# Two-layer edge-filtered graph network with windowed gathers, sorted scatters, layer norm

A Trainium2 kernel in raw Bass, and a series of changes to it. Each change is traced through the code, then its result is given.

The edges are cut into 403 tiles of 1024, and each tile is handled in windows of `WIN` destination nodes whose number is read from `nwin` at run time. Layer 0 gathers rows of `x`, sums them per window with one-hot matmuls, computes each tile's hidden filter rows into `hid_d`, and plans row numbers for a later sort of the messages. Layer 1 reloads those rows, forms filters and messages, scatters the messages into `sorted_d`, and from tile 103 on loads sorted blocks back and sums them in turns of three. SP, PE, ACT, Pool and DVE run separate streams. Counting semaphores order them, many started with a credit, so that a wait value names the exact earlier job whose buffer is free or filled.

## The inputs

The reference program's inputs, by name, type and shape:

~~~text
x: float32 [12500, 128]
src: int32 [412500]
dst: int32 [412500]
edge_attr_50: float32 [412500, 50]
edge_weight: float32 [412500]
L0_gnn_W1: float32 [128, 128]
L0_gnn_b1: float32 [128]
L0_gnn_W2: float32 [128, 128]
L0_gnn_b2: float32 [128]
L1_gnn_lin1_w: float32 [128, 128]
L1_gnn_nn_w1: float32 [128, 50]
L1_gnn_nn_b1: float32 [128]
L1_gnn_nn_w2: float32 [128, 128]
L1_gnn_nn_b2: float32 [128]
L1_gnn_lin2_w: float32 [128, 128]
L1_gnn_lin2_b: float32 [128]
~~~

## The kernel

This version passes the check below. Parts that the changes do not touch are left out, as marked.

~~~python
from contextlib import ExitStack
import concourse.bass as bass
from concourse import mybir
D = 128
P = 128
N = 12500
E = 412500
GAUSS = 50
UNIT = 512
G = UNIT // P
UNITS = -(-N // UNIT)
NPAD = UNITS * UNIT
SUB = 8
HALF = SUB // 2
HE = HALF * P
TE = SUB * P
T = -(-E // TE)
EPAD = T * TE
NGRP = -(-T // P)
WIN = 42
KEEP = 3 * WIN
MAXJOBS = T * (-(-N // WIN))
LN_EPS = 1e-5
CREDIT = 4
CUTOFF = 10.0
PI = 3.141592653589793
MAGIC = 1.5 * 2.0 ** 23
NB = NPAD // P
RW = 132
BLOCK = 512
PARTS = 4
PT = -(-T // PARTS)
PART_COLS = PT * SUB
TURN = 3
SLOTS = TURN * PT
PART_ROWS = SLOTS * BLOCK
TABLES = 2
TABLE_PARTS = PARTS // TABLES
TABLE_TILES = TABLE_PARTS * PT
TABROWS = TABLE_PARTS * PART_ROWS
BEHIND = 2
SUMMING = T - PT - BEHIND
PAIRS = NB + SUB
PLAN_STEPS = 9
assert PT * TE // BLOCK + NB < SLOTS and NB < PT
def edge_network_kernel(nc, x_rows, x_cols, src_cols, dst_cols, w_cols, dst_rows,
                        attr_cols, W1, b1, W2, b2, lin1T, nn1T, nn2T, nnb2, lin2T, lin2b, out):
    f32, i32, i16, bf16 = mybir.dt.float32, mybir.dt.int32, mybir.dt.int16, mybir.dt.bfloat16
    ALU = mybir.AluOpType
    ACT = mybir.ActivationFunctionType
    AX = mybir.AxisListType
    ds = bass.ds
    ctx = ExitStack()
    with ctx:
        def sb(name, shape, dt):
            return ctx.enter_context(nc.sbuf_tensor(name, shape, dt))
        def sem(name):
            return ctx.enter_context(nc.semaphore(name))
        dst16 = nc.dram_tensor("dst16", [T, TE], i16, kind="Internal").ap()
        base_d = nc.dram_tensor("base_d", [NGRP * P, 1], i32, kind="Internal").ap()
        nwin_d = nc.dram_tensor("nwin_d", [NGRP * P, 1], i32, kind="Internal").ap()
        hid_d = nc.dram_tensor("hidden", [T + 1, 2, P, HE], f32, kind="Internal").ap()
        x1_d = nc.dram_tensor("x1_d", [NPAD, D], f32, kind="Internal").ap()
        h1_parts = nc.dram_tensor("h1_parts", [NPAD, 3 * D], bf16, kind="Internal").ap()
        spare = nc.dram_tensor("spare", [32, 16], f32, kind="Internal").ap()
        sorted_d = [nc.dram_tensor(f"sorted_messages{k}", [TABROWS + TE, RW], f32, kind="Internal").ap() for k in range(TABLES)]
# ... lines 67 to 88 left out
        spare_rows = sb("spare_rows", [P, SUB], f32)
        half_pi = sb("half_pi", [P, 1], f32)
        eps = sb("eps", [P, 1], f32)
        ones3 = sb("ones3", [P, P], bf16)
        bias3 = {n: sb(f"bias3_{n}", [P, HE], bf16) for n in ("b2", "nnb2", "lin2b")}
        zero = sb("zero", [P, 4 * RW], f32)
        zero16 = sb("zero16", [P, P], bf16)
        ends = sb("ends", [P, PARTS * PT], i32)
        tail = sb("tail", [P, 1], i32)
        slot_node = sb("slot_node", [P, PARTS * SLOTS], i32)
        slot_row = sb("slot_row", [P, PARTS * SLOTS], i32)
        w_sb = {n: sb(f"w_{n}", [P, D], f32) for n in ("W1", "W2", "lin1T", "nn2T", "lin2T")}
        nn1 = sb("nn1", [P, D], f32)
        b1c = sb("b1c", [P, 1], f32)
        bank = [ctx.enter_context(nc.psum_tensor(f"bank{i}", [P, 512], f32)) for i in range(8)]
        aggT = sb("aggT", [D, NPAD + P], f32)
        x_loaded = sem("x_loaded")
        gathered = [sem(f"gathered{s}") for s in range(SUB)]
        landed = [sem(f"landed{h}") for h in range(2)]
        with ExitStack() as c0:
            def sb0(name, shape, dt):
                return c0.enter_context(nc.sbuf_tensor(name, shape, dt))
# ... lines 111 to 128 left out
            COLS = T * SUB
# ... lines 130 to 134 left out
            with nc.Block() as block:
                @block.sync
                def _(sp):
                    for i in range(NGRP):
                        sp.dma_start(rows_i[0:g[i], i, :], dst_rows[P * i:P * i + g[i], :]).then_inc(dst_in[i], 16)
                    sp.dma_start(wgt[:, :], w_cols).then_inc(w_in, 16)
                    sp.wait_ge(s_win, 1)
                    sp.dma_start(base_d[:, :].rearrange("(i p) o -> p i o", p=P), least[:, :].rearrange("p (i o) -> p i o", o=1), allow_slow_non_contiguous=True).then_inc(win_st, 16)
                    sp.dma_start(nwin_d[:, :].rearrange("(i p) o -> p i o", p=P), most[:, :].rearrange("p (i o) -> p i o", o=1), allow_slow_non_contiguous=True).then_inc(win_st, 16)
                    sp.wait_ge(win_st, 32)
                    sp.dma_start(base[:, 0:T], base_d[0:T, :].rearrange("t o -> o t").broadcast_to([P, T])).then_inc(s_tab, 16)
                    sp.dma_start(nwin[:, 0:T], nwin_d[0:T, :].rearrange("t o -> o t").broadcast_to([P, T])).then_inc(s_tab, 16)
                    for i in range(NGRP):
                        sp.wait_ge(dst_half, i + 1)
                        sp.dma_start(dst16[P * i:P * i + g[i], :], rows_h[0:g[i], i, :]).then_inc(s_st, 16)
                    sp.wait_ge(s_st, 16 * NGRP)
                    sp.wait_ge(s_tab, 32)
                @block.scalar
                def _(act):
# ... lines 154 to 170 left out
                    act.wait_ge(turns_done, 3)
                    nc.scalar.activation(turned, turned, ACT.Abs).then_inc(env_steps, 1)
                    act.wait_ge(env_steps, 1)
                    nc.scalar.activation(turned, turned, ACT.Sin, bias=half_pi[:, 0:1], scale=-PI / (2 * CUTOFF)).then_inc(env_steps, 1)
# ... lines 175 to 223 left out
                        for k in range(3):
                            pool.dma_start(bias3[n][k:k + 1, :], bpart[0:1, k, i, :, :].rearrange("o a d -> o (a d)")).then_inc(s_b3, 16)
                    pool.wait_ge(s_b3, 16 * 9)
                    for s in range(SUB):
                        pool.wait_ge(gathered[s], 16)
                @block.vector
                def _(dve):
                    dve.memset(least[:, :], 0).then_inc(cleared, 1)
                    dve.memset(most[:, :], 0).then_inc(cleared, 1)
                    dve.wait_ge(cleared, 2)
                    dve.wait_ge(s_brow, 48)
                    hi, mid, lo = (bpart[0:1, k, :, 0, :] for k in range(3))
                    dve.tensor_copy(hi, brow[:, :, :]).then_inc(s_split, 1)
                    dve.wait_ge(s_split, 1)
                    dve.tensor_tensor(brest[:, 0, :, :], brow[:, :, :], hi, ALU.subtract).then_inc(s_split, 1)
                    dve.wait_ge(s_split, 2)
                    dve.tensor_copy(mid, brest[:, 0, :, :]).then_inc(s_split, 1)
                    dve.wait_ge(s_split, 3)
                    dve.tensor_tensor(lo, brest[:, 0, :, :], mid, ALU.subtract).then_inc(s_split, 1)
# ... lines 243 to 252 left out
                    dve.wait_ge(s_dv, 2 * NGRP + 1)
                    dve.tensor_scalar(span_f[:, :], most[:, :], (WIN - 1) / 2, 1.0 / WIN, ALU.subtract, ALU.mult).then_inc(s_dv, 1)
                    dve.wait_ge(s_dv, 2 * NGRP + 2)
                    dve.tensor_single_scalar(span_f[:, :], span_f[:, :], MAGIC, ALU.add).then_inc(s_dv, 1)
# ... lines 257 to 275 left out
                    for b in range(NB):
                        dve.wait_ge(counted0, b)
                        count_bucket(dve, counts, bucket16, cols, hits, 0, b).then_inc(counted0, 1)
                    dve.wait_ge(s_tab, 32)
                    dve.tensor_copy(basef[:, :], base[:, 0:T])
        with ExitStack() as c1:
            def sb1(name, shape, dt):
                return c1.enter_context(nc.sbuf_tensor(name, shape, dt))
            with ExitStack() as c2:
                def sb2(name, shape, dt):
                    return c2.enter_context(nc.sbuf_tensor(name, shape, dt))
# ... lines 287 to 315 left out
                parts = [(q, q * PT, min((q + 1) * PT, T)) for q in range(PARTS)]
                def made(k, h):
                    return 2 * k + h + 1
                def taken_up(k, h):
                    return 2 * k + h + 3
                with nc.Block() as block:
                    @block.sync
                    def _(sp):
                        sp.dma_start(aggT[:, 0:NPAD], x_cols).then_inc(x_loaded, 16)
                        for n, v in (("W1", W1), ("W2", W2), ("lin1T", lin1T), ("nn2T", nn2T), ("lin2T", lin2T)):
                            sp.dma_start(w_sb[n][:, :], v).then_inc(weights_in, 16)
                        sp.dma_start(b1c[:, :], b1).then_inc(weights_in, 16)
                        def store_hidden(t, h):
                            wait_apart(sp, hid_set, taken_up(t, h), passed_sp)
                            sp.dma_start(hid_d[ds(t, 1), h, :, :].rearrange("o p e -> (o p) e"), hid[h][:, :]).then_inc(hid_st[h], 16)
                        for h in range(2):
                            prime(sp, spare[16 + h:17 + h, :], hid_st[h], zero)
                        sp.wait_ge(attr_padded, 2)
                        end = sp.alloc_register("sp0_end")
                        for k in range(TABLES):
                            with sp.Fori(k * TABLE_TILES, min((k + 1) * TABLE_TILES, T)) as t:
                                for h in range(2):
                                    wait_apart(sp, z1_set, made(t, h), passed_sp)
                                    sp.dma_start(attr[h][0:GAUSS + 1, :], attr_cols[:, ds(t * TE + h * HE, HE)]).then_inc(attr_in[h], 16)
                                for h in range(2):
                                    store_hidden(t, h)
                                wait_apart(sp, ends_ready, t + 1, passed_sp)
                                sp.reg_load(end, ends[0:1, ds(t, 1)])
                                row = sp.snap(end, min_val=0, max_val=TABROWS - BLOCK)
                                sp.dma_start(sorted_d[k][ds(row, BLOCK), :].rearrange("(p g) d -> p (g d)", p=P), zero[:, :]).then_inc(blocks_cleared, 16)
                        for h in range(2):
                            store_hidden(T, h)
                        for h in range(2):
                            sp.wait_ge(hid_st[h], 16 * (T + 2))
                        sp.wait_ge(blocks_cleared, 16 * T)
                        sp.wait_ge(weights_in, 16 * 6)
                        sp.wait_ge(x_loaded, 16)
                    @block.scalar
                    def _(act):
                        def soft_1(t, h):
                            act.wait_ge(z1_set, made(t, h))
                            act.wait_ge(hid_set, made(t, h))
                            nc.scalar.activation(soft1[h][:, :], bank[2 + h][:, :], ACT.Abs).then_inc(abs1, 1)
                            act.wait_ge(abs1, made(t, h))
                            nc.scalar.activation(soft1[h][:, :], soft1[h][:, :], ACT.Exp, scale=-1.0).then_inc(exp1, 1)
                            act.wait_ge(exp1, made(t, h))
                            nc.scalar.activation(soft1[h][:, :], soft1[h][:, :], ACT.Ln, bias=0.5, scale=0.5).then_inc(ln1, 1)
                        nc.scalar.preload_act_table_set("natural_log_exp_and_others")
# ... lines 364 to 380 left out
                    def _(pool):
                        jobs = TileTable(pool, "pool0", nwin)
                        with pool.Fori(0, T) as t:
                            windows = jobs.windows()
                            with pool.Fori(0, windows):
                                j = jobs.number()
                                for s in range(SUB):
                                    if s == HALF + 1:
                                        jobs.read_ahead(t)
                                    if s % HALF == 0:
                                        pool.wait_ge(gidx_ready[s // HALF], j + 1)
                                    wait_apart(pool, summed, SUB * j + s + 1, passed)
                                    pool.indirect_dma_start(
                                        xg[s][:, :], None, x_rows,
                                        bass.IndirectOffsetOnAxis(ap=gidx[s // HALF][:, s % HALF:s % HALF + 1], axis=0),
                                    ).then_inc(gathered[s], 16)
                                jobs.step()
                    @block.tensor
                    def _(pe):
                        def plan_part(q):
                            pe.wait_ge(bucket_counts, NB + q * PT)
                            nc.tensor.matmul(bank[5][0:NB, 0:1], counts[:, 0:NB], ones[:, 0:1], start=True, stop=True).then_inc(planned, 1)
                            pe.wait_ge(plan, PLAN_STEPS * q + 3)
# ... lines 404 to 406 left out
                            pe.wait_ge(plan, PLAN_STEPS * q + 5)
                            nc.tensor.matmul(bank[4][:, 0:SLOTS], ones16[0:NB, :], at_or_past[0:NB, :], start=True, stop=True).then_inc(planned, 1)
                        nc.tensor.matmul(bank[0][:, 0:WIN], lower[:, :], zero16[:, 0:WIN], start=True, stop=True).then_inc(summed, SUB)
                        for h in range(2):
                            nc.tensor.matmul(bank[2 + h][:, :], ident[:, :], zero[:, 0:HE], start=True, stop=True).then_inc(z1_set, 1)
                        pe.sem_inc(counted, 1)
                        jobs = TileTable(pe, "pe0", nwin)
# ... lines 414 to 437 left out
                    def _(dve):
# ... lines 439 to 452 left out
                        def hidden(t, h):
                            dve.wait_ge(ln1, made(t, h))
                            dve.wait_ge(hid_st[h], 16 * (t + 1))
                            dve.scalar_tensor_tensor(hid[h][:, :], bank[2 + h][:, :], 0.0, soft1[h][:, :], ALU.max, ALU.add).then_inc(hid_set, 1)
                        def plan_part(q):
                            base_row = q % TABLE_PARTS * PART_ROWS
# ... lines 459 to 478 left out
                            dve.tensor_single_scalar(slot_node[:, at], bank[4][:, 0:SLOTS], float(P), ALU.mult)
                            dve.scalar_tensor_tensor(used[:, :], bank[4][:, 0:SLOTS], NB - 0.5, slot_rows[:, :], ALU.is_lt, ALU.mult).then_inc(plan, 1)
                            dve.wait_ge(plan, PLAN_STEPS * q + 8)
                            dve.tensor_single_scalar(slot_row[:, at], used[:, :], float(base_row), ALU.add).then_inc(plan, 1)
                            dve.wait_ge(plan, PLAN_STEPS * (q + 1))
                        dve.sem_inc(flushed, 1)
# ... lines 485 to 487 left out
                        for q, first, past_last in parts:
                            plan_part(q)
                            with dve.Fori(first, past_last) as t:
# ... lines 491 to 500 left out
                                with dve.Fori(0, windows):
# ... lines 502 to 511 left out
                                    dve.tensor_tensor(onehot[:, :, :], onehot[:, :, :], wide(wgt[:, ds(here, SUB)], WIN),
                                                      ALU.mult).then_inc(onehot_ready, 1)
                                    dve.tensor_single_scalar(rel[:, :], rel[:, :], float(WIN), ALU.subtract).then_inc(rel_set, 1)
                                    dve.reg_mov(last, node)
                                    jobs.read_ahead(t)
# ... lines 517 to 524 left out
                                dve.wait_ge(counted, t + 2)
                                dve.tensor_tensor(seen[:, :], seen[:, :], bank[6][:, 0:NB], ALU.add).then_inc(seen_set, 1)
                                dve.wait_ge(ahead_set, t + 1)
                                dve.tensor_tensor(count[:, :, 0:NB], oha[:, :, :], tall(ahead[:, :], NB), ALU.mult).then_inc(count_set, 1)
                                dve.wait_ge(pair_set, 2 * t + 2)
                                dve.wait_ge(count_set, t + 1)
                                dve.tensor_reduce(rank[:, ds(here, SUB)], count[:, :, :], axis=AX.X, op=ALU.add).then_inc(rank_set, 1)
                                hidden(t, 0)
                                if q + 1 < PARTS:
                                    dve.wait_ge(bucket_counts, NB + t)
                                    count_bucket(dve, counts, bucket16, cols, hits, q + 1, t - first).then_inc(bucket_counts, 1)
                                hidden(t, 1)
                        end = jobs.number()
                        before = dve.snap(last, min_val=0, max_val=NPAD - WIN)
                        dve.wait_ge(summed, SUB * (end + 1))
                        add_window(before, end + 1)
                        for h in range(2):
                            hidden(T, h)
                        dve.tensor_scalar(turns_f[:, 0:1], bank[5][:, 256 + NB - 1:256 + NB], float(TURN * ((PARTS - 1) * PT - SUMMING) + 1), 1.0 / TURN,
# ... lines 544 to 549 left out
        with ExitStack() as c4:
            layer1_edges(nc, sem, lambda n, s, d: c4.enter_context(nc.sbuf_tensor(n, s, d)), dst16, hid_d,
                         h1_parts, sorted_d, dstf, rank, meta, cols, neg_cols, basef, base, nwin, pidx, spare_rows,
                         ones3, landed, bias3, w_sb["nn2T"], bank, aggT, slot_node, slot_row, tail)
        with ExitStack() as c6:
            layer1_nodes(nc, sem, lambda n, s, d: c6.enter_context(nc.sbuf_tensor(n, s, d)), x1_d, aggT, w_sb["lin2T"],
                         bias3, ones3, ident, eps, zero, spare, bank, out)
def done(c, h):
    return 2 * c + h + CREDIT + 1
def freed(c, h):
    return 2 * c + h + CREDIT - 1
class TileTable:
# ... lines 562 to 569 left out
    def windows(self):
        self.engine.reg_mov(self.count, self.next_count)
        if self.base is not None:
            self.engine.reg_mov(self.node, self.next_node)
        return self.engine.snap(self.count, min_val=1, max_val=-(-N // WIN))
    def number(self):
        return self.engine.snap(self.job, min_val=0, max_val=MAXJOBS)
    def first_node(self):
        return self.engine.snap(self.node, min_val=0, max_val=NPAD - WIN)
    def read_ahead(self, t):
        self.engine.reg_load(self.next_count, self.nwin[0:1, bass.ds(t + 1, 1)])
        if self.base is not None:
            self.engine.reg_load(self.next_node, self.base[0:1, bass.ds(t + 1, 1)])
    def step(self):
        self.engine.reg_add(self.job, self.job, 1)
        if self.base is not None:
            self.engine.reg_add(self.node, self.node, WIN)
def count_bucket(dve, counts, bucket16, cols, hits, q, b):
    first, past_last = q * PART_COLS, min((q + 1) * PART_COLS, T * SUB)
    return dve.tensor_scalar(hits[:, 0:past_last - first], bucket16[:, first:past_last], cols[:, bass.ds(b, 1)], 0.0,
                             mybir.AluOpType.is_equal, mybir.AluOpType.add, accum_out=counts[:, bass.ds(b, 1)])
def prime(engine, spare, semaphore, zero):
    engine.dma_start(spare, zero[0:1, 0:16]).then_inc(semaphore, 16)
def wait_apart(engine, semaphore, value, passed):
    engine.wait_ge(semaphore, value)
    engine.sem_inc(passed, 1)
LN_STEPS = 2 + 3 * G
# ... lines 597 to 602 left out
Y_SET, VAR_SET, LN_DONE = 1, 1 + 2 * G, LN_STEPS
# ... lines 604 to 644 left out
def layer0_nodes(nc, sem, sbuf, aggT, x_rows, x1_d, h1_parts, w_sb, b1c, bias3, ones3, ident, eps, zero, spare, bank, landed):
    f32, bf16, i32 = mybir.dt.float32, mybir.dt.bfloat16, mybir.dt.int32
    ALU, ACT = mybir.AluOpType, mybir.ActivationFunctionType
# ... lines 648 to 660 left out
    with nc.Block() as block:
        @block.sync
        def _(sp):
            def load(c, h):
                k = h % 2
                sp.wait_ge(steps, ln_step(c, h - 2, Y_SET))
                sp.dma_start(xr[k][:, :, :], unit_rows(x_rows, c, h)).then_inc(xr_in[k], 16)
            def store_x1(c, h):
                k = h % 2
                sp.wait_ge(steps, ln_step(c, h, LN_DONE))
                sp.dma_start(unit_rows(x1_d, c, h), x1[k][:, :, :]).then_inc(x1_stored[k], 16)
            def store_parts(c, h):
                k = h % 2
                sp.wait_ge(parts_set, done(c, h))
                sp.dma_start(unit_rows(h1_parts, c, h), parts[k][:, :, :, :].rearrange("p g k d -> p g (k d)")).then_inc(parts_stored[k], 16)
            for k in range(2):
                for i, stored in enumerate((x1_stored, parts_stored)):
                    prime(sp, spare[8 + 3 * k + i:9 + 3 * k + i, :], stored[k], zero)
            in_turn(sp, (3, load), (2, store_x1), (0, store_parts))
            for k in range(2):
                for stored in (x1_stored, parts_stored):
                    sp.wait_ge(stored[k], 16 * (1 + (UNITS + 1 - k) // 2))
# ... lines 683 to 717 left out
        def _(act):
            def relu(c, h):
# ... lines 720 to 722 left out
                nc.scalar.activation(hidT[k][:, :, :], bank[k][:, :].rearrange("f (p g) -> f g p", g=G), ACT.Relu,
                                     bias=b1c[:, 0:1]).then_inc(hid, 1)
            def root(c, h):
                k = h % 2
                act.wait_ge(steps, ln_step(c, h, VAR_SET))
                nc.scalar.activation(std[k][:, :], mean_var[k][:, :, 1], ACT.Sqrt, bias=eps[:, 0:1]).then_inc(std_set, 1)
            def take_x1T(c, h):
                k = h % 2
                act.wait_ge(turned, done(c, h))
                act.wait_ge(lin, freed(c, h))
                nc.scalar.activation(x1T[k][:, :], bank[4 + k][:, :], ACT.Copy).then_inc(x1T_set, 1)
            def take_h1(c, h):
                k = h % 2
                act.wait_ge(lin, done(c, h))
                act.wait_ge(rest_set, freed(c, h))
                nc.scalar.activation(h1[k][:, :, :], bank[6 + k][:, :].rearrange("p (g d) -> p g d", g=G),
                                     ACT.Copy).then_inc(h1_set, 1)
                act.wait_ge(parts_stored[k], 16 * (turns(c, h) + 1))
                act.wait_ge(h1_set, done(c, h))
                nc.scalar.activation(parts[k][:, :, 0, :], h1[k][:, :, :], ACT.Copy).then_inc(high_set, 1)
                act.wait_ge(rest_set, done(c, h))
                nc.scalar.activation(parts[k][:, :, 2, :], rest[k][:, :, :], ACT.Copy).then_inc(mid_set, 1)
# ... lines 745 to 753 left out
        def _(pool):
            for h in range(2):
                for k in range(2 * HALF):
                    prime(pool, spare[16 + 8 * h + k:17 + 8 * h + k, :], landed[h], zero)
            for h in range(2):
                pool.wait_ge(landed[h], 16 * 2 * HALF)
        @block.vector
        def _(dve):
# ... lines 762 to 768 left out
            def norm(c, h):
                k = h % 2
                dve.wait_ge(std_set, done(c, h))
                dve.wait_ge(x1_stored[k], 16 * (turns(c, h) + 1))
                wait_apart(dve, turned, freed(c, h), passed)
                layer_norm_rows(dve, steps, passed, c, h, y[k], mean_var[k], std[k], rstd[k], x1[k])
            def second_part(c, h):
                k = h % 2
                dve.wait_ge(high_set, done(c, h))
                dve.wait_ge(parts_set, freed(c, h))
                dve.tensor_tensor(rest[k][:, :, :], h1[k][:, :, :], parts[k][:, :, 0, :], ALU.subtract).then_inc(rest_set, 1)
            def third_part(c, h):
# ... lines 781 to 788 left out
def layer1_edges(nc, sem, sbuf, dst16, hid_d, h1_parts, sorted_d, dstf, rank, meta, cols, neg_cols, basef, base, nwin,
# ... lines 790 to 794 left out
    filt = [sbuf(f"filt{h}", [P, HE], f32) for h in range(2)]
    rows = [sbuf(f"rows{h}", [P, HALF, RW], f32) for h in range(2)]
    sidx = [sbuf(f"sidx{h}", [P, HALF], i32) for h in range(2)]
    dstb, ohT = sbuf("dstb", [P, TE], i16), sbuf("ohT", [P, TE], bf16)
    h1w = sbuf("h1w", [P, D], bf16)
    rel0, lowest = sbuf("rel0", [P, 1], f32), sbuf("lowest", [P, 1], f32)
    off, away, aside = (sbuf(n, [P, SUB], f32) for n in ("off", "away", "aside"))
    block_rows = [sbuf(f"block_rows{u}", [P, HALF, RW], f32) for u in range(TURN)]
    hot = [sbuf(f"hot{u}", [P, HALF, P], f32) for u in range(TURN)]
    sums = [bank[0], bank[1], bank[6]]
    hid_in = [sem(f"hid_in{h}") for h in range(2)]
    dstb_in, h1w_in = sem("dstb_in"), sem("h1w_in")
    z2_set, taken, abs2, exp2, ln2 = (sem(n) for n in ("z2_set", "taken_set", "abs2", "exp2", "ln2"))
    oh_set, filt_set, msg_set, meta_set, sidx_set = (sem(n) for n in ("oh_set", "filt_set", "msg_set", "meta_set", "sidx_set"))
    off_set, rel_set, zeros_set = sem("off_set"), sem("rel1_set"), sem("zeros_set")
    passed, passed_sp = sem("e_passed_pool"), sem("e_passed_sp")
    block_in = [sem(f"block_in{u}") for u in range(TURN)]
    hotD_set, hotA_set, dist_set, summed1, added = (sem(n) for n in ("hotD_set", "hotA_set", "dist_set", "summed1", "added"))
    alone = PT + BEHIND
    most_turns = PARTS * PT - SUMMING - 1
    def room(j):
        return 16 * HALF * (j + 2)
    def tail_turns(engine):
        return engine.value_load(tail[0:1, 0:1], min_val=1, max_val=most_turns)
    with nc.Block() as block:
        @block.sync
        def _(sp):
            jobs = TileTable(sp, "sp1", nwin, base)
            at = [sp.alloc_register(f"sp1_block_row{u}") for u in range(TURN)]
            begun = [sp.alloc_register(f"sp1_begun{k}") for k in range(3)]
            def load_hidden(t):
                sp.reg_mov(begun[2], begun[1])
                sp.reg_mov(begun[1], begun[0])
                sp.reg_mov(begun[0], jobs.job)
                j = jobs.number()
                for h in range(2):
                    wait_apart(sp, z2_set, freed(j, h), passed_sp)
                    sp.dma_start(hid[h][:, :], hid_d[ds(t + 1, 1), h, :, :].rearrange("o p e -> (o p) e")).then_inc(hid_in[h], 16)
            def load_windows(t):
                windows = jobs.windows()
                with sp.Fori(0, windows):
                    j = jobs.number()
                    node = jobs.first_node()
                    wait_apart(sp, oh_set, j + 1, passed_sp)
                    sp.dma_start(dstb[:, :], dst16[ds(t, 1), :].broadcast_to([P, TE])).then_inc(dstb_in, 16)
                    wait_apart(sp, taken, freed(j, 1), passed_sp)
                    for k in range(3):
                        sp.dma_start(h1w[WIN * k:WIN * (k + 1), :], h1_parts[ds(node, WIN), k * D:(k + 1) * D]).then_inc(h1w_in, 16)
                    jobs.read_ahead(t)
                    jobs.step()
            def find_blocks(i):
                for u in range(TURN):
                    sp.reg_load(at[u], slot_row[0:1, ds(i * TURN + u, 1)])
            def load_blocks(i, table):
                for u in range(TURN):
                    row = sp.snap(at[u], min_val=0, max_val=TABROWS - BLOCK)
                    wait_apart(sp, summed1, TURN * i + u + 1, passed_sp)
                    sp.dma_start(block_rows[u][:, :, :].rearrange("p g d -> p (g d)"),
                                 table[ds(row, BLOCK), :].rearrange("(p g) d -> p (g d)", p=P)).then_inc(block_in[u], 16)
            for k in range(3):
                sp.reg_mov(begun[k], 0)
            sp.wait_ge(zeros_set, 1)
            with sp.Fori(0, alone) as t:
                load_hidden(t)
                load_windows(t)
            for k, past_last in enumerate((alone + TABLE_TILES, T)):
                with sp.Fori(alone + k * TABLE_TILES, past_last) as t:
                    load_hidden(t)
                    find_blocks(t - alone)
                    for h in range(2):
                        wait_apart(sp, landed[h], room(sp.snap(begun[2], min_val=0, max_val=MAXJOBS)), passed_sp)
                    load_blocks(t - alone, sorted_d[k])
                    load_windows(t)
            for h in range(2):
                wait_apart(sp, landed[h], room(jobs.number()), passed_sp)
            with sp.Fori(0, tail_turns(sp) + 1) as k:
                find_blocks(k + SUMMING)
                load_blocks(k + SUMMING, sorted_d[TABLES - 1])
        @block.tensor
        def _(pe):
            jobs = TileTable(pe, "pe1", nwin)
            def second_layer(t, j, h):
                pe.wait_ge(filt_set, freed(j, h))
                nc.tensor.matmul(bank[2 + h][:, :], ones3[:, :], bias3["nnb2"][:, :], start=True, stop=False)
                pe.wait_ge(hid_in[h], 16 * (t + 1))
                for s in range(HALF):
                    ins = nc.tensor.matmul(bank[2 + h][:, s * P:s * P + P], hid[h][:, s * P:s * P + P], nn2T[:, :],
                                           start=False, stop=(s == HALF - 1))
                ins.then_inc(z2_set, 1)
            def take_h1(j, h):
                pe.wait_ge(oh_set, j + 2)
                pe.wait_ge(h1w_in, 48 * (j + 1))
                pe.wait_ge(msg_set, freed(j, h))
                for s in range(HALF):
                    at = h * HE + s * P
                    ins = nc.tensor.matmul(bank[4 + h][:, s * P:s * P + P], ohT[:, at:at + P], h1w[:, :], start=True, stop=True)
                ins.then_inc(taken, 1)
            def windows_of(t):
                windows = jobs.windows()
                with pe.Fori(0, windows):
                    j = jobs.number()
                    second_layer(t, j, 0)
                    second_layer(t, j, 1)
                    jobs.read_ahead(t)
                    take_h1(j, 0)
                    take_h1(j, 1)
                    jobs.step()
            def sum_turn(i):
                for u in range(TURN):
                    pe.wait_ge(added, TURN * i + u + 1)
                    pe.wait_ge(hotD_set, TURN * i + u + 1)
                    pe.wait_ge(hotA_set, TURN * i + u + 1)
                    for s in range(HALF):
                        ins = nc.tensor.matmul(sums[u][:, 0:P], block_rows[u][:, s, 0:D], hot[u][:, s, :],
                                               start=(s == 0), stop=(s == HALF - 1))
                    ins.then_inc(summed1, 1)
            for s in (z2_set, taken):
                pe.sem_inc(s, CREDIT)
            pe.sem_inc(summed1, TURN)
            with pe.Fori(0, alone) as t:
                windows_of(t)
            with pe.Fori(alone, T) as t:
                windows_of(t)
                sum_turn(t - alone)
            with pe.Fori(0, tail_turns(pe)) as k:
                sum_turn(k + SUMMING)
        @block.scalar
        def _(act):
            jobs = TileTable(act, "act1", nwin)
            def softplus_2(j, h):
                act.wait_ge(z2_set, done(j, h))
                act.wait_ge(filt_set, freed(j, h))
                nc.scalar.activation(soft2[h][:, :], bank[2 + h][:, :], ACT.Abs).then_inc(abs2, 1)
                act.wait_ge(abs2, done(j, h))
                nc.scalar.activation(soft2[h][:, :], soft2[h][:, :], ACT.Exp, scale=-1.0).then_inc(exp2, 1)
                act.wait_ge(exp2, done(j, h))
                nc.scalar.activation(soft2[h][:, :], soft2[h][:, :], ACT.Ln, bias=0.5, scale=0.5).then_inc(ln2, 1)
            def put_meta(j, h, here):
                act.wait_ge(landed[h], room(j))
                mine = meta[:, ds(here + h * HALF, HALF), :]
                nc.scalar.activation(rows[h][:, :, D:D + 2], mine, ACT.Copy)
# ... lines 936 to 943 left out
                    jobs.read_ahead(t)
                    softplus_2(j, 1)
                    put_meta(j, 1, here)
                    jobs.step()
            def hot_turn(i):
                for u in range(TURN):
                    act.wait_ge(block_in[u], 16 * (i + 1))
                    act.wait_ge(summed1, TURN * i + u + 1)
                    for k in range(2):
                        nc.scalar.activation(hot[u][:, 2 + k, :], cols[:, :], ACT.Abs,
                                             bias=block_rows[u][:, 2 + k, D:D + 1]).then_inc(dist_set, 1)
                    for k in range(2):
                        act.wait_ge(dist_set, 2 * TURN * i + 2 * u + k + 1)
                        ins = nc.scalar.activation(hot[u][:, 2 + k, :], hot[u][:, 2 + k, :], ACT.Relu,
                                                   bias=block_rows[u][:, 2 + k, D + 1:D + 2], scale=block_rows[u][:, 2 + k, D + 2:D + 3])
                    ins.then_inc(hotA_set, 1)
            nc.scalar.preload_act_table_set("natural_log_exp_and_others")
            for s in (abs2, exp2, ln2, meta_set):
                act.sem_inc(s, CREDIT)
            with act.Fori(0, alone) as t:
                windows_of(t)
            hot_turn(0)
            with act.Fori(alone, T) as t:
# ... lines 967 to 971 left out
        def _(pool):
            jobs = TileTable(pool, "pool1", nwin)
            def scatter(j, h, table):
                pool.wait_ge(sidx_set, done(j, h))
                pool.wait_ge(meta_set, done(j, h))
                for s in range(HALF):
                    if s == 0:
                        wait_apart(pool, msg_set, done(j, h), passed)
                    else:
                        pool.sem_inc(passed, 1)
                    pool.indirect_dma_start(table, bass.IndirectOffsetOnAxis(ap=sidx[h][:, s:s + 1], axis=0),
                                            rows[h][:, s, :], None).then_inc(landed[h], 16)
            for k in range(TABLES):
                with pool.Fori(k * TABLE_TILES, min((k + 1) * TABLE_TILES, T)) as t:
                    windows = jobs.windows()
                    with pool.Fori(0, windows):
                        j = jobs.number()
                        scatter(j, 0, sorted_d[k])
                        jobs.read_ahead(t)
                        scatter(j, 1, sorted_d[k])
                        jobs.step()
            for h in range(2):
                pool.wait_ge(landed[h], room(jobs.number()))
        @block.vector
        def _(dve):
            jobs = TileTable(dve, "dve1", nwin)
            nodes = [dve.alloc_register(f"dve1_node{u}") for u in range(TURN)]
            def one_hot(j):
                dve.wait_ge(dstb_in, 16 * (j + 1))
                dve.wait_ge(taken, freed(j, 1))
                dve.tensor_single_scalar(ohT[:, :], dstb[:, :], rel0[:, 0:1], ALU.is_equal).then_inc(oh_set, 1)
            def find_rows(j, here):
# ... lines 1004 to 1007 left out
                dve.wait_ge(off_set, 4 * j + 3)
                dve.scalar_tensor_tensor(aside[:, :], off[:, :], WIN * WIN / 4, away[:, :], ALU.is_gt, ALU.mult).then_inc(off_set, 1)
            def message(j, h, here):
                dve.wait_ge(ln2, done(j, h))
                dve.wait_ge(msg_set, freed(j, h))
                dve.scalar_tensor_tensor(filt[h][:, :], bank[2 + h][:, :], 0.0, soft2[h][:, :], ALU.max, ALU.add).then_inc(filt_set, 1)
                dve.wait_ge(off_set, 4 * j + 4)
                dve.wait_ge(landed[h], room(j))
                dve.tensor_tensor(sidx[h][:, :], rank[:, ds(here + h * HALF, HALF)], aside[:, h * HALF:(h + 1) * HALF],
                                  ALU.subtract).then_inc(sidx_set, 1)
# ... lines 1018 to 1021 left out
            def windows_of(t):
# ... lines 1023 to 1028 left out
                with dve.Fori(0, windows):
# ... lines 1030 to 1036 left out
                    dve.tensor_single_scalar(lowest[:, :], lowest[:, :], float(WIN), ALU.add)
                    dve.tensor_single_scalar(rel0[:, :], rel0[:, :], float(WIN), ALU.add).then_inc(rel_set, 1)
                    jobs.step()
            def hot_block(i, u):
# ... lines 1041 to 1072 left out
def layer1_nodes(nc, sem, sbuf, x1_d, aggT, lin2T, bias3, ones3, ident, eps, zero, spare, bank, out):
    f32 = mybir.dt.float32
    ALU, ACT = mybir.AluOpType, mybir.ActivationFunctionType
# ... lines 1076 to 1087 left out
        def _(sp):
            def load_x1(c, h):
                k = h % 2
                sp.wait_ge(steps, ln_step(c, h - 2, Y_SET))
                sp.dma_start(x1[k][:, :, :], node_rows(x1_d, c, h)).then_inc(x1_in[k], 16)
            in_turn(sp, (1, load_x1))
        @block.tensor
        def _(pe):
            def linear(u):
                k = u % 2
                pe.wait_ge(steps, ln_step(0, u - 2, Y_SET))
                nc.tensor.matmul(bank[2 + k][:, :], ones3[:, :], bias3["lin2b"][:, :], start=True, stop=False)
                for g in range(G):
                    at = u * UNIT + g * P
                    ins = nc.tensor.matmul(bank[2 + k][:, g * P:g * P + P], aggT[:, at:at + P], lin2T[:, :],
                                           start=False, stop=(g == G - 1))
                ins.then_inc(lin, 1)
            pe.sem_inc(lin, CREDIT)
            for u in range(UNITS):
                linear(u)
        @block.scalar
        def _(act):
            def root(c, h):
                k = h % 2
                act.wait_ge(steps, ln_step(c, h, VAR_SET))
                nc.scalar.activation(std[k][:, :], mean_var[k][:, :, 1], ACT.Sqrt, bias=eps[:, 0:1]).then_inc(std_set, 1)
            def norm(c, h):
                k = h % 2
                act.wait_ge(steps, ln_step(c, h, LN_DONE))
                wait_apart(act, stored[k], 16 * (c + h // 2 + 1), passed_act)
                for g in range(G):
                    nc.scalar.activation(o[k][:, g, :], y[k][:, g, :], ACT.Identity,
                                         bias=shift[k][:, g:g + 1], scale=rstd[k][:, g:g + 1]).then_inc(o_set, 1)
            act.sem_inc(std_set, CREDIT)
            act.sem_inc(o_set, 2 * G)
            in_turn(act, (0, root), (0, norm))
        @block.gpsimd
        def _(pool):
            def store(c, h):
                k = h % 2
                pool.wait_ge(o_set, rows_done(c, h))
                pool.dma_start(node_rows(out, c, h), o[k][:, :, :]).then_inc(stored[k], 16)
            for k in range(2):
                prime(pool, spare[24 + k:25 + k, :], stored[k], zero)
            in_turn(pool, (0, store))
            for k in range(2):
                pool.wait_ge(stored[k], 16 * (1 + (UNITS + 1 - k) // 2))
        @block.vector
        def _(dve):
            def residual(c, h):
                k = h % 2
                dve.wait_ge(o_set, rows_freed(c, h))
                dve.wait_ge(lin, done(c, h))
                dve.wait_ge(x1_in[k], 16 * (c + h // 2 + 1))
                dve.tensor_tensor(y[k][:, :, :], bank[2 + k][:, :].rearrange("p (g d) -> p g d", g=G),
                                  x1[k][:, :, :], ALU.add).then_inc(steps, 1)
                layer_norm_stats(dve, steps, passed, c, h, y[k], stats[k], mean_var[k])
            def factors(c, h):
                k = h % 2
                dve.wait_ge(std_set, done(c, h))
                wait_apart(dve, o_set, rows_freed(c, h), passed)
                layer_norm_factors(dve, steps, passed, c, h, mean_var[k], std[k], rstd[k], shift[k])
            dve.sem_inc(steps, 2 * LN_STEPS)
            in_turn(dve, (0, residual), (0, factors))
_OUTS = [((NPAD, D), "float32")]
def kernel(x, src, dst, edge_attr_50, edge_weight, L0_gnn_W1, L0_gnn_b1, L0_gnn_W2, L0_gnn_b2,
# ... lines 1154 to 1180 left out
    args = {n: nc.dram_tensor(n, a.shape, mybir.dt.from_np(a.dtype), kind="ExternalInput").ap() for n, a in ins.items()}
    out = nc.dram_tensor("out", (NPAD, D), mybir.dt.float32, kind="ExternalOutput").ap()
# ... lines 1183 to 1186 left out
~~~

## The check

Each version is built for the chip and then run in the instruction-level simulator with its race detector on. The run must end, and the outputs must be finite and agree with the reference within bounds. A version can fail by a data race (a PSUM bank conflict among them), a semaphore race, a deadlock, NaN or inf, wrong values, a read of memory that it has not written, or a refusal by the build. The simulator fills memory that was never written with NaN and refuses most reads of bytes that still belong to an earlier tile.

## Change 1, to the kernel above

This one passes the check and is taken as given; some later changes start from it.

~~~diff
--- before.py
+++ after.py
@@ -531,7 +531,6 @@
                                 dve.tensor_reduce(rank[:, ds(here, SUB)], count[:, :, :], axis=AX.X, op=ALU.add).then_inc(rank_set, 1)
                                 hidden(t, 0)
                                 if q + 1 < PARTS:
-                                    dve.wait_ge(bucket_counts, NB + t)
                                     count_bucket(dve, counts, bucket16, cols, hits, q + 1, t - first).then_inc(bucket_counts, 1)
                                 hidden(t, 1)
                         end = jobs.number()
@@ -822,19 +821,17 @@
             jobs = TileTable(sp, "sp1", nwin, base)
             at = [sp.alloc_register(f"sp1_block_row{u}") for u in range(TURN)]
             begun = [sp.alloc_register(f"sp1_begun{k}") for k in range(3)]
-            def load_hidden(t):
+            def loads(t):
                 sp.reg_mov(begun[2], begun[1])
                 sp.reg_mov(begun[1], begun[0])
                 sp.reg_mov(begun[0], jobs.job)
-                j = jobs.number()
-                for h in range(2):
-                    wait_apart(sp, z2_set, freed(j, h), passed_sp)
-                    sp.dma_start(hid[h][:, :], hid_d[ds(t + 1, 1), h, :, :].rearrange("o p e -> (o p) e")).then_inc(hid_in[h], 16)
-            def load_windows(t):
                 windows = jobs.windows()
                 with sp.Fori(0, windows):
                     j = jobs.number()
                     node = jobs.first_node()
+                    for h in range(2):
+                        wait_apart(sp, z2_set, freed(j, h), passed_sp)
+                        sp.dma_start(hid[h][:, :], hid_d[ds(t + 1, 1), h, :, :].rearrange("o p e -> (o p) e")).then_inc(hid_in[h], 16)
                     wait_apart(sp, oh_set, j + 1, passed_sp)
                     sp.dma_start(dstb[:, :], dst16[ds(t, 1), :].broadcast_to([P, TE])).then_inc(dstb_in, 16)
                     wait_apart(sp, taken, freed(j, 1), passed_sp)
@@ -855,16 +852,14 @@
                 sp.reg_mov(begun[k], 0)
             sp.wait_ge(zeros_set, 1)
             with sp.Fori(0, alone) as t:
-                load_hidden(t)
-                load_windows(t)
+                loads(t)
             for k, past_last in enumerate((alone + TABLE_TILES, T)):
                 with sp.Fori(alone + k * TABLE_TILES, past_last) as t:
-                    load_hidden(t)
+                    loads(t)
                     find_blocks(t - alone)
                     for h in range(2):
                         wait_apart(sp, landed[h], room(sp.snap(begun[2], min_val=0, max_val=MAXJOBS)), passed_sp)
                     load_blocks(t - alone, sorted_d[k])
-                    load_windows(t)
             for h in range(2):
                 wait_apart(sp, landed[h], room(jobs.number()), passed_sp)
             with sp.Fori(0, tail_turns(sp) + 1) as k:
@@ -873,10 +868,10 @@
         @block.tensor
         def _(pe):
             jobs = TileTable(pe, "pe1", nwin)
-            def second_layer(t, j, h):
+            def second_layer(j, h):
                 pe.wait_ge(filt_set, freed(j, h))
                 nc.tensor.matmul(bank[2 + h][:, :], ones3[:, :], bias3["nnb2"][:, :], start=True, stop=False)
-                pe.wait_ge(hid_in[h], 16 * (t + 1))
+                pe.wait_ge(hid_in[h], 16 * (j + 1))
                 for s in range(HALF):
                     ins = nc.tensor.matmul(bank[2 + h][:, s * P:s * P + P], hid[h][:, s * P:s * P + P], nn2T[:, :],
                                            start=False, stop=(s == HALF - 1))
@@ -893,8 +888,8 @@
                 windows = jobs.windows()
                 with pe.Fori(0, windows):
                     j = jobs.number()
-                    second_layer(t, j, 0)
-                    second_layer(t, j, 1)
+                    second_layer(j, 0)
+                    second_layer(j, 1)
                     jobs.read_ahead(t)
                     take_h1(j, 0)
                     take_h1(j, 1)
~~~

## Change 2, to the kernel above

~~~diff
--- before.py
+++ after.py
@@ -17,7 +17,7 @@
 T = -(-E // TE)
 EPAD = T * TE
 NGRP = -(-T // P)
-WIN = 42
+WIN = 21
 KEEP = 3 * WIN
 MAXJOBS = T * (-(-N // WIN))
 LN_EPS = 1e-5
@@ -835,6 +835,9 @@
                 with sp.Fori(0, windows):
                     j = jobs.number()
                     node = jobs.first_node()
+                    for h in range(2):
+                        wait_apart(sp, z2_set, freed(j, h), passed_sp)
+                        sp.dma_start(hid[h][:, :], hid_d[ds(t + 1, 1), h, :, :].rearrange("o p e -> (o p) e")).then_inc(hid_in[h], 16)
                     wait_apart(sp, oh_set, j + 1, passed_sp)
                     sp.dma_start(dstb[:, :], dst16[ds(t, 1), :].broadcast_to([P, TE])).then_inc(dstb_in, 16)
                     wait_apart(sp, taken, freed(j, 1), passed_sp)
~~~

The change halves `WIN` to 21 and adds a load of both `hid` halves to every window in `load_windows`, while `load_hidden` still loads them once per tile. Two things are to be checked: whether `hid_in[h]` at `16 * (t + 1)` means every load into the `hid[h]` that `second_layer` reads has landed, and whether `h1w` partitions from the new `KEEP` upward hold defined values.

`load_hidden(0)` takes `j = 0` and awaits `z2_set` at `freed(0, h)`, which is 3 and 4. PE's `pe.sem_inc(s, CREDIT)` supplies 4 without a matmul, so both loads go out. `load_windows(0)` reads the same `jobs.job`, which only `jobs.step()` moves, so its new wait has the same value and is met already. SP sends a second load into `hid[0]` without having awaited the first one's 16 on `hid_in[0]`. The Trainium skill's page "DMA: Bandwidth & Descriptors" orders two DMAs by the completion count alone, not by their queue. The two writes of `hid[0]` race.

The count is wrong too. A tile of one window adds 32, so `second_layer` in tile 1, awaiting `16 * (t + 1)` = 32, is let through by tile 0's loads. That comes after the first pair of writes.

The three `h1w` loads fill partitions 0 to 62, and the rest keep what stood there at `zeros_set`. Those loads follow the racing ones in SP's stream, so the race is met before them.

Verdict: it fails with a data race.

Result: the version failed with a data race.

~~~text
RaceCondition: Single-core race (core 0)
WRITE(e_hid0) without proper synchronization with prior op WRITE(e_hid0) that updates hid_in0 to 16, but this WRITE only waited on hid_in0 >= 0. Both are SDMA packets (numbered per (queue, engine) ring, over the whole run, in the order their producers registered them): prior is packets on HWDGE queue of SP (qSPDynamicHW) engines 0,1,2,3,4,5,6,7,8,9,10,11,12,13,14,15 (#2118 on engine 0); current is packets on HWDGE queue of SP (qSPDynamicHW) engines 0,1,2,3,4,5,6,7,8,9,10,11,12,13,14,15 (#2120 on engine 0): same ring (engine 0), but no packet from #2118 up to (not including) #2120 carries DMB o [cut]
[cut]
~~~

## Change 3, on top of change 1

~~~diff
--- before.py
+++ after.py
@@ -531,6 +531,7 @@
                                 dve.tensor_reduce(rank[:, ds(here, SUB)], count[:, :, :], axis=AX.X, op=ALU.add).then_inc(rank_set, 1)
                                 hidden(t, 0)
                                 if q + 1 < PARTS:
+                                    dve.wait_ge(bucket_counts, NB + t)
                                     count_bucket(dve, counts, bucket16, cols, hits, q + 1, t - first).then_inc(bucket_counts, 1)
                                 hidden(t, 1)
                         end = jobs.number()
@@ -800,6 +801,7 @@
     off, away, aside = (sbuf(n, [P, SUB], f32) for n in ("off", "away", "aside"))
     block_rows = [sbuf(f"block_rows{u}", [P, HALF, RW], f32) for u in range(TURN)]
     hot = [sbuf(f"hot{u}", [P, HALF, P], f32) for u in range(TURN)]
+    dist = [sbuf(f"dist{k}", [P, P], f32) for k in range(2)]
     sums = [bank[0], bank[1], bank[6]]
     hid_in = [sem(f"hid_in{h}") for h in range(2)]
     dstb_in, h1w_in = sem("dstb_in"), sem("h1w_in")
@@ -945,11 +947,11 @@
                     act.wait_ge(block_in[u], 16 * (i + 1))
                     act.wait_ge(summed1, TURN * i + u + 1)
                     for k in range(2):
-                        nc.scalar.activation(hot[u][:, 2 + k, :], cols[:, :], ACT.Abs,
+                        nc.scalar.activation(dist[k][:, :], cols[:, :], ACT.Abs,
                                              bias=block_rows[u][:, 2 + k, D:D + 1]).then_inc(dist_set, 1)
                     for k in range(2):
                         act.wait_ge(dist_set, 2 * TURN * i + 2 * u + k + 1)
-                        ins = nc.scalar.activation(hot[u][:, 2 + k, :], hot[u][:, 2 + k, :], ACT.Relu,
+                        ins = nc.scalar.activation(hot[u][:, 2 + k, :], dist[k][:, :], ACT.Relu,
                                                    bias=block_rows[u][:, 2 + k, D + 1:D + 2], scale=block_rows[u][:, 2 + k, D + 2:D + 3])
                     ins.then_inc(hotA_set, 1)
             nc.scalar.preload_act_table_set("natural_log_exp_and_others")
~~~

The change restores the `bucket_counts` wait before `count_bucket` and makes `hot_turn` write its Abs results to two new buffers, `dist`, from which the Relu fills `hot[u]`. Two things are to be checked: whether each Relu has read `dist[k]` before the next block's Abs overwrites it, and whether `dist_set` at the awaited count means that the matching Abs has written `dist[k]`.

For each `u`, `hot_turn` issues two Abs into `dist[0]` and `dist[1]`, then two Relus that read them. The Abs of the next block writes `dist[0]` after awaiting only `block_in` and `summed1`. In turn 0, block 1, the `summed1` value is 2, and `pe.sem_inc(summed1, TURN)` has already put 3 there; `block_in[1]` comes from SP's load. Neither reports block 0's Relu. The latest of its own completions that ACT has awaited is `dist_set` at 2, block 0's second Abs, which precedes both Relus. The new write of `dist[0]` is therefore unordered against the Relu's read of it.

By the Trainium skill's ScalarE page neighbouring ACTIVATEs overlap by about 93 ns, and the Relu on `dist[1]`, longer than that, stands between. By that timing a chip is unlikely to be harmed, but the check requires a semaphore.

`dist_set` stands at 6i + 2u + k before Abs `k` of block `u` and at one more after it, which is the awaited value. That place holds, as does `bucket_counts`, which DVE's own earlier calls raise.

Verdict: it fails with a data race.

Result: the version failed with a data race.

~~~text
RaceCondition: Single-core race (core 0)
WRITE(dist0) without proper synchronization with prior op READ(dist0) which is Activation instruction #4454, but this WRITE is only synchronized with Activation instructions through #4453.
Prior Instruction I-3172 : ACT Activation wait:S[dist_set]>=1 out=[dt.float32@hot0_set+256:[[512, 128], [1, 128]]] in=[dt.float32@dist0_set:[[128, 128], [1, 128]], dt.float32@block_rows0_set+393:[[528, 128], [1, 1]], dt.float32@block_rows0_set+394:[[528, 128], [1, 1]], 0] func=ActivationFunctionType.Relu 
Current Instruction I-3177 : ACT Activation wait:S[summed1]>=2 out=[dt.float32@dist0_set:[[128, 128], [1, 128]]] in=[dt.float32@cols_set:[[128, 128], [1, 128]], dt.float32@block_rows1_set+392:[[528, 128], [1, 1]], 1, 0] func=ActivationFunctionType.Abs  update:S[dist_set]++1
~~~

## Change 4, on top of change 1

~~~diff
--- before.py
+++ after.py
@@ -531,6 +531,7 @@
                                 dve.tensor_reduce(rank[:, ds(here, SUB)], count[:, :, :], axis=AX.X, op=ALU.add).then_inc(rank_set, 1)
                                 hidden(t, 0)
                                 if q + 1 < PARTS:
+                                    dve.wait_ge(bucket_counts, NB + t)
                                     count_bucket(dve, counts, bucket16, cols, hits, q + 1, t - first).then_inc(bucket_counts, 1)
                                 hidden(t, 1)
                         end = jobs.number()
@@ -845,7 +846,7 @@
             def load_blocks(i, table):
                 for u in range(TURN):
                     row = sp.snap(at[u], min_val=0, max_val=TABROWS - BLOCK)
-                    wait_apart(sp, summed1, TURN * i + u + 1, passed_sp)
+                    sp.wait_ge(summed1, TURN * i + u + 1)
                     sp.dma_start(block_rows[u][:, :, :].rearrange("p g d -> p (g d)"),
                                  table[ds(row, BLOCK), :].rearrange("(p g) d -> p (g d)", p=P)).then_inc(block_in[u], 16)
             for k in range(3):
@@ -858,10 +859,10 @@
                     loads(t)
                     find_blocks(t - alone)
                     for h in range(2):
-                        wait_apart(sp, landed[h], room(sp.snap(begun[2], min_val=0, max_val=MAXJOBS)), passed_sp)
+                        sp.wait_ge(landed[h], room(sp.snap(begun[2], min_val=0, max_val=MAXJOBS)))
                     load_blocks(t - alone, sorted_d[k])
             for h in range(2):
-                wait_apart(sp, landed[h], room(jobs.number()), passed_sp)
+                sp.wait_ge(landed[h], room(jobs.number()))
             with sp.Fori(0, tail_turns(sp) + 1) as k:
                 find_blocks(k + SUMMING)
                 load_blocks(k + SUMMING, sorted_d[TABLES - 1])
~~~

The change restores the `bucket_counts` wait before `count_bucket` and turns the `wait_apart` calls on `summed1` and `landed` in layer 1's sync stream into plain `wait_ge` calls, without the `passed_sp` increment. Two things are to be checked: whether each load into `block_rows[u]` is still held by both `landed` waits and its `summed1` wait, and whether nothing depends on the dropped `passed_sp` increments.

A plain `wait_ge` is the first line of `wait_apart`, and the values are unchanged, so SP still passes `landed[0]`, `landed[1]` and `summed1` before each load. `room(j)` is 64 * (j + 2): the primes put 8 * 16 = 128 on each `landed[h]`, and every job adds 4 * 16 = 64. `room` of `begun[2]` thus stands for all jobs before tile t - 2. `summed1` starts at 3 and gains 3 a turn, so `TURN * i + u + 1` is reached once turn i - 1 has summed block `u`. Those matmuls had themselves awaited `hotD_set` and `hotA_set`. Each load is held by all three.

`wait_apart` increments its last argument only after its wait has passed, so the increment holds back nothing in SP's stream. Layer 1's sync, tensor and gpsimd streams are printed whole, and `passed_sp` occurs there only as that argument. Consecutive plain waits already stand in `sum_turn`, on `added`, `hotD_set` and `hotA_set`. The restored wait at `NB + t` is met by the t calls of `count_bucket` issued before it.

Verdict: it passes the check.

Result: the version passed the check.

## Change 5, to the kernel above

This one passes the check and is taken as given; a later change starts from it.

~~~diff
--- before.py
+++ after.py
@@ -17,7 +17,7 @@
 T = -(-E // TE)
 EPAD = T * TE
 NGRP = -(-T // P)
-WIN = 42
+WIN = 21
 KEEP = 3 * WIN
 MAXJOBS = T * (-(-N // WIN))
 LN_EPS = 1e-5
~~~

## Change 6, on top of change 5

~~~diff
--- before.py
+++ after.py
@@ -864,7 +864,6 @@
                     for h in range(2):
                         wait_apart(sp, landed[h], room(sp.snap(begun[2], min_val=0, max_val=MAXJOBS)), passed_sp)
                     load_blocks(t - alone, sorted_d[k])
-                    load_windows(t)
             for h in range(2):
                 wait_apart(sp, landed[h], room(jobs.number()), passed_sp)
             with sp.Fori(0, tail_turns(sp) + 1) as k:
~~~

The change removes the `load_windows(t)` call from the sync engine's loop over tiles from `alone` onward, leaving `load_hidden`, `find_blocks` and `load_blocks` there. Two things are to be checked: whether `dstb_in` and `h1w_in` still reach the counts that `one_hot` and `take_h1` await for those tiles, and whether the sync engine's `jobs.job` stays in step with the other engines' job numbers.

Every window of tiles 0 to 102 adds 16 to `dstb_in` and 48 to `h1w_in`. Let J be the first job of tile 103. The counts now stay at 16 * J and 48 * J, while `one_hot(J)` awaits `16 * (j + 1)` and `take_h1` awaits `48 * (j + 1)`. Both would wait for ever. PE's `second_layer` for job J comes before `take_h1` and needs neither.

SP's `jobs.step()` stood in `load_windows`, so its `jobs.job` stays at J. `load_hidden(103)` awaits `z2_set` at `freed(J, h)` = 2J + h + 3, reached when job J - 1's matmuls end, and loads `hid[h]`. PE then reads it for job J. SP passes `landed` for jobs before tile 101 and `summed1` at 1, 2 and 3, which the credit of 3 supplies. `load_hidden(104)` awaits the same `freed(J, h)`, already met, and overwrites `hid[0]` with no order behind job J's read.

This race is met first, because SP reaches it without anything from tile 103's `one_hot` or `take_h1`; the starved waits only park DVE and PE.

Verdict: it fails with a data race.

Result: the version failed with a data race.

~~~text
RaceCondition: Single-core race (core 0)
WRITE(e_hid0) without proper synchronization with prior op READ(e_hid0) which is PE instruction #12168, but this WRITE is only synchronized with PE instructions through #12158. The current op is SDMA packets on HWDGE queue of SP (qSPDynamicHW) engines 0,1,2,3,4,5,6,7,8,9,10,11,12,13,14,15 (#3153 on engine 0).
Prior Instruction I-2856 :  PE Matmult wait:S[hid_in0]>=R[PE_tmp_2853] out=[dt.float32@bank2_set:[[512, 128], [1, 128]]] in=[dt.float32@w_nn2T_set:[[128, 128], [1, 128]], dt.float32@e_hid0_set:[[512, 128], [1, 128]]] start_tensor_calc=False stop_tensor_calc=False tile_size=(128, 128) tile_position=(0, 0) 
[cut]
~~~

## Change 7, on top of change 1

~~~diff
--- before.py
+++ after.py
@@ -531,6 +531,7 @@
                                 dve.tensor_reduce(rank[:, ds(here, SUB)], count[:, :, :], axis=AX.X, op=ALU.add).then_inc(rank_set, 1)
                                 hidden(t, 0)
                                 if q + 1 < PARTS:
+                                    dve.wait_ge(bucket_counts, NB + t)
                                     count_bucket(dve, counts, bucket16, cols, hits, q + 1, t - first).then_inc(bucket_counts, 1)
                                 hidden(t, 1)
                         end = jobs.number()
~~~

The change puts back the `bucket_counts` wait at `NB + t` before layer 0's per-tile `count_bucket`, keeping the per-window `hid` loads. Two things are to be checked: whether `bucket_counts` can reach `NB + t` before tile `t`'s own `count_bucket` runs, and whether `hid_in[h]` at `16 * (j + 1)` means window `j`'s load of `hid[h]` has landed.

PE's `plan_part(0)` awaits `bucket_counts` at `NB + q * PT` = 100 before any tile has counted, so the first 100 do not depend on tiles. `count_bucket` adds one in each tile with `q + 1 < PARTS`, that is in tiles 0 to 302 in unbroken order. Before tile t, t calls stand earlier in DVE's stream, and their completion brings the semaphore to `NB + t`. Beyond the first 100, DVE waits only for its own past work, and each call finds the previous write of `hits` finished.

`loads` issues one load per window and half, adding 16 to `hid_in[h]`, so job j's load takes the count from 16 * j to 16 * (j + 1). Job j + 1's load first awaits `z2_set` at `freed(j + 1, h)` = 2j + h + 5. From the credit of 4, that value is reached by `second_layer(j, h)`, whose matmuls had awaited `16 * (j + 1)`. At most one load per half is in flight, so no later load can fill the count early, and none overwrites `hid[h]` before it is read.

Verdict: it passes the check.

Result: the version passed the check.

## Change 8, on top of change 7

~~~diff
--- before.py
+++ after.py
@@ -326,7 +326,7 @@
                             sp.dma_start(w_sb[n][:, :], v).then_inc(weights_in, 16)
                         sp.dma_start(b1c[:, :], b1).then_inc(weights_in, 16)
                         def store_hidden(t, h):
-                            wait_apart(sp, hid_set, taken_up(t, h), passed_sp)
+                            sp.wait_ge(hid_set, taken_up(t, h))
                             sp.dma_start(hid_d[ds(t, 1), h, :, :].rearrange("o p e -> (o p) e"), hid[h][:, :]).then_inc(hid_st[h], 16)
                         for h in range(2):
                             prime(sp, spare[16 + h:17 + h, :], hid_st[h], zero)
@@ -335,7 +335,7 @@
                         for k in range(TABLES):
                             with sp.Fori(k * TABLE_TILES, min((k + 1) * TABLE_TILES, T)) as t:
                                 for h in range(2):
-                                    wait_apart(sp, z1_set, made(t, h), passed_sp)
+                                    sp.wait_ge(z1_set, made(t, h))
                                     sp.dma_start(attr[h][0:GAUSS + 1, :], attr_cols[:, ds(t * TE + h * HE, HE)]).then_inc(attr_in[h], 16)
                                 for h in range(2):
                                     store_hidden(t, h)
~~~

The change replaces `wait_apart` by a plain `wait_ge` before the `hid_d` stores in `store_hidden` and before the `attr` loads in layer 0's sync stream, so `passed_sp` is no longer incremented there. Two things are to be checked: whether each `attr[h]` load is still held until `z1_set` reaches `made(t, h)`, and whether each store of `hid[h]` is held until `hid_set` reaches `taken_up(t, h)`.

`wait_apart` consists of `engine.wait_ge(semaphore, value)` and then `engine.sem_inc(passed, 1)`. The change keeps the first line, with the same arguments, directly before the `attr` load. The value `made(t, h)` is 2t + h + 1: 1 and 2 in tile 0, which PE's two opening matmuls into `bank[2 + h]` supply, and 805 and 806 in tile 402. By the Trainium skill's DMA page a wait is taken on the issuing sequencer before the DMA is dispatched. SP cannot send a load of `attr[h]` while `z1_set` is lower.

`store_hidden` keeps its value too: `taken_up(t, h)` is 2t + h + 3, from 3 and 4 up to 809 and 810 at t = `T`. Its wait again stands directly before the store. `hid_set` is raised by the DVE instruction that writes `hid[h]`, and that instruction is preceded by the wait on `hid_st[h]` at `16 * (t + 1)`, so write and store still alternate. The lost increments came after waits that had already passed, and held back neither DMA. In the printed lines of layer 0 `passed_sp` occurs only as the last argument of `wait_apart`, and no wait names it.

Verdict: it passes the check.

Result: the version passed the check.
